# A change to a kernel

A Trainium2 kernel in raw Bass. Each change is traced through the code before it is run; then its result is given, and at the end why.

## The inputs

From the reference program:

~~~python
kernel_name = 'mk_xattn_ffn_d1_seqx_r8_75fbd6'
~~~

The reference program's inputs, by name, type and shape:

~~~text
x: float32 [2, 512, 128]
ctx_1024: float32 [2, 154, 128]
L0_xattn_ln_m_g: float32 [128]
L0_xattn_ln_m_b: float32 [128]
L0_xattn_ln_l_g: float32 [128]
L0_xattn_ln_l_b: float32 [128]
L0_xattn_Wq: float32 [128, 1024]
L0_xattn_Wkv: float32 [128, 2048]
L0_xattn_Wout: float32 [1024, 128]
L0_ffn_Wg: float32 [128, 8]
L0_ffn_W1: float32 [8, 128, 256]
L0_ffn_b1: float32 [8, 256]
L0_ffn_W2: float32 [8, 256, 128]
L0_ffn_b2: float32 [8, 128]
~~~

## The kernel

This version passes the check below. Parts that the changes do not touch are left out, as marked.

~~~python
from contextlib import ExitStack
import concourse.bass as bass
from concourse import mybir
F32 = mybir.dt.float32
F32R = mybir.dt.float32r
ALU = mybir.AluOpType
ACT = mybir.ActivationFunctionType
AX = mybir.AxisListType
P = 128
B, N, D = 2, 512, 128
M = 154
H, HD = 16, 64
PAIRS = H // 2
STEPS = PAIRS * B
J = N + M
# ... lines 16 to 21 stand in the diff
HC = HID // P
EPS = 1e-5
SCALE = HD ** -0.5
GROUPS = KT // 2
UNITS = 6
TURN = 32
RING = 8
# ... lines 29 to 47 stand in the diff
            return stack.enter_context(nc.sbuf_tensor(name, shape, dt))
        def ps(name, shape):
            return stack.enter_context(nc.psum_tensor(name, shape, F32))
        def sem(name):
            return stack.enter_context(nc.semaphore(name))
        x_tok = sb("x_tok", [P, B, QT, D])
        acc = x_tok
        ctx_tok = sb("ctx_tok", [CP, B, CT, D])
        rows = sb("rows", [E * HC + 4, P])
        cols = sb("cols", [P, E * HC + 4])
        ident = sb("ident", [P, P])
# ... lines 59 to 65 left out
        moments = sb("moments", [P, B, QT + CT, 2])
        var_eps = sb("var_eps", [P, B, QT + CT])
        rstd = sb("rstd", [P, B, QT + CT])
        normed = sb("normed", [P, B, QT + CT, D])
        kv_t = sb("kv_t", [P, B, J])
        kv_hi = sb("kv_hi", [P, B, J], F32R)
# ... lines 72 to 74 left out
        wqk_lo = sb("wqk_lo", [P, 2, 2, P], F32R)
        wv_raw = sb("wv_raw", [P, 2 * P])
        wv_hi = sb("wv_hi", [P, 2, 2 * P], F32R)
# ... lines 78 to 84 stand in the diff
        probs = sb("probs", [P, RING, 2, N])
        psum_acc = sb("psum_acc", [P, 2, 2, N])
        recips = sb("recips", [P, 2, N])
        o_t = sb("o_t", [P, B, PAIRS, N])
        wout_sb = sb("wout_sb", [P, PAIRS, D])
# ... lines 90 to 110 left out
        sc = ps("sc", [P, 2, 2, N])
        mx = ps("mx", [P, 2, N])
        pj = ps("pj", [P, N])
        o_ps = ps("o_ps", [P, N])
        first_k = [sc[:, 0, half, :] for half in range(2)]
        x1_ps = [mx[:, 0, :], o_ps[:, :]]
# ... lines 117 to 129 left out
        cols_ready = sem("cols_ready")
# ... lines 131 to 133 left out
        rstd_ready = sem("rstd_ready")
        normed_ready = sem("normed_ready")
        normed1_ready = sem("normed1_ready")
        norm_turned = sem("norm_turned")
        kv_ready = sem("kv_ready")
        kv_hi_ready = sem("kv_hi_ready")
        kv_lo_ready = sem("kv_lo_ready")
        wqk_hi_ready = sem("wqk_hi_ready")
        wqk_split = sem("wqk_split")
        wqk0_hi_ready = sem("wqk0_hi_ready")
        wqk0_split = sem("wqk0_split")
        wv0_hi_ready = sem("wv0_hi_ready")
        wv0_split = sem("wv0_split")
        wv_hi_ready = sem("wv_hi_ready")
        wv_split = sem("wv_split")
        q_ready = sem("q_ready")
        k_ready = sem("k_ready")
        v_ready = sem("v_ready")
        q_hi_done = sem("q_hi_done")
        q_lo_done = sem("q_lo_done")
        k_hi_done = sem("k_hi_done")
        k_lo_done = sem("k_lo_done")
        v_copied = sem("v_copied")
        mx_ready = sem("mx_ready")
        max_done = sem("max_done")
        neg_ready = sem("neg_ready")
        neg_turned = sem("neg_turned")
        row_done = sem("row_done")
# ... lines 162 to 167 left out
        sum_copied = sem("sum_copied")
        recip_done = sem("recip_done")
        o_norm = sem("o_norm")
        out_proj = sem("out_proj")
        x1_ready = sem("x1_ready")
# ... lines 173 to 176 left out
        x2_hi = sem("x2_hi")
        x2_lo = sem("x2_lo")
        logits_ready = sem("logits_ready")
        gate_sub = sem("gate_sub")
        gate_exp = sem("gate_exp")
        score_ready = sem("score_ready")
        score_turned = sem("score_turned")
        score_copied = sem("score_copied")
# ... lines 185 to 188 left out
        y_ready = sem("y_ready")
        acc_v = sem("acc_v")
        stored = sem("stored")
        block = stack.enter_context(nc.Block())
        wq_pair = wq.rearrange("d (r c) -> d r c", c=P)
# ... lines 194 to 202 stand in the diff
                sp.dma_start(x_tok[:, b], x[b].rearrange("(t p) d -> p t d", p=P)).then_inc(x_in[b], 16)
                if b == 0:
                    sp.dma_start(ctx_tok[:, :, :, :].rearrange("p b t d -> p (b t) d"),
                                 ctx_in.rearrange("b (t p) d -> p (b t) d", p=CP)).then_inc(ctx_loaded, 16)
            sp.dma_start(rows[0:E * HC, :], b1.rearrange("e (c p) -> (e c) p", p=P)).then_inc(rows_loaded, 16)
# ... lines 208 to 228 left out
            sp.dma_start(w2_sb[:, :, :], w2.rearrange("e (c p) d -> p (e c) d", p=P)).then_inc(tail_loaded, 16)
            sp.dma_start(wg_sb[:, :], wg).then_inc(tail_loaded, 16)
            sp.dma_start(b2_sb[:, :], b2).then_inc(tail_loaded, 16)
            for e in range(2):
                load_w1(e)
# ... lines 234 to 247 stand in the diff
                pe.matmul(out_ap, st_hi, mv_hi, start=True, stop=False)
                pe.matmul(out_ap, st_hi, mv_lo, start=False, stop=False)
                return pe.matmul(out_ap, st_lo, mv_hi, start=False, stop=True)
            def project_q(n, bank=pj):
                b, w = batch_of(n), pair_of(n) % 2
                three(bank[:, :], wqk_hi[:, w, 0, :], wqk_lo[:, w, 0, :], kv_hi[:, b, 0:N], kv_lo[:, b, 0:N]) \
                    .then_inc(q_ready, 1)
            def project_k(n, half, bank=pj):
# ... lines 256 to 270 stand in the diff
                pe.wait_ge(k_hi_done, 2 * n + (1 if u < QT else 2))
                tiles = [u] if u < QT else [2 * (u - QT), 2 * (u - QT) + 1]
# ... lines 273 to 285 stand in the diff
                    pe.wait_ge(q_lo_done, s + 1)
                    pe.wait_ge(k_lo_done, 2 * (s + 1))
                e = s * KT + kt
                if e >= 2:
                    pe.wait_ge(exp_done, e - 1)
                at = slice(kt * KP, (kt + 1) * KP)
                for k_part, q_part in ((0, 0), (0, 1), (1, 0)):
                    for h in range(2):
                        r = slice(h * HD, (h + 1) * HD)
                        pe.matmul(sc[0:KP, kt % 2, h, :], k_pair[r, s % QKB, k_part, at],
                                  q_pair[r, s % QKB, q_part, :], start=(k_part + q_part == 0), stop=False)
            def shift(s, g):
                if g == 0:
                    pe.wait_ge(row_done, s + 1)
                for n in range(4):
                    r = slice(n * TURN, (n + 1) * TURN)
                    mm = pe.matmul(sc[0:KP, n // 2, n % 2, :], ones_r[r, :], max_row[r, s % 2, :],
# ... lines 303 to 319 stand in the diff
                pe.wait_ge(added, (KT - 1) * (s + 1))
                for h in range(2):
                    mm = pe.matmul(bank[h * HD:(h + 1) * HD, :], ones[0:KP, :], psum_acc[0:KP, s % 2, h, :],
                                   start=True, stop=True)
                mm.then_inc(sum_ready, 1)
            pe.wait_ge(consts, 1)
            pe.wait_ge(rows_loaded, 16 * 5)
# ... lines 327 to 335 stand in the diff
                        at = slice((n - QT) * CP, (n - QT + 1) * CP)
                        mm = pe.transpose(bank[:, 1, at], normed[0:CP, b, n, :], ident[0:CP, 0:CP])
                    if n in (QT - 1, QT + CT - 1):
                        mm.then_inc(norm_turned, 1)
            turn_inputs(0, mx)
            pe.wait_ge(kv_lo_ready, 1)
            pe.wait_ge(wqk0_split, 1)
            project_q(0)
            project_k(0, 0, first_k[0])
# ... lines 345 to 417 stand in the diff
                        pe.wait_ge(v_copied, v_count(*v_thirds(s, 0)))
# ... lines 419 to 424 stand in the diff
                pv(s, 1)
# ... lines 426 to 437 stand in the diff
                if made:
                    lead(s + 2, 1)
                shift(s, 2)
                if made:
                    if s >= 1:
                        pe.wait_ge(sum_copied, s)
                    else:
                        pe.wait_ge(k_lo_done, 2 * (s + 2) + 1)
# ... lines 446 to 456 stand in the diff
                        if t == 0 and r == PAIRS - 1:
                            pe.wait_ge(o_norm, STEPS if b else STEPS - 2)
                        mm = pe.matmul(bank[:, t * P:(t + 1) * P], o_t[:, b, r, t * P:(t + 1) * P],
                                       wout_sb[:, r, :], start=(r == 0), stop=(r == PAIRS - 1))
# ... lines 461 to 467 stand in the diff
                    pe.wait_ge(sum_copied, STEPS - 1)
                for t in range(QT):
                    mm = pe.transpose(pj[:, t * P:(t + 1) * P], normed[:, b, t, :], ident[:, :])
                mm.then_inc(x2_turned, 1)
# ... lines 472 to 485 stand in the diff
            def bias_term(b):
                pe.wait_ge(score_copied, b + 1)
                pe.wait_ge(x2_lo, b + 1)
                for t in range(QT):
                    mm = pe.matmul(pj[:, t * P:(t + 1) * P], score_t[:, b, t * P:(t + 1) * P],
# ... lines 491 to 505 left out
            def expert_out(g):
                e = g % E
                if g >= 2:
                    pe.wait_ge(acc_v, QT * (g - 1))
                else:
                    pe.wait_ge(gate_sub if g else x1_ready, 1)
                pe.wait_ge(relu_done, HC * (g + 1))
                for t in range(QT):
                    for c in range(HC):
# ... lines 515 to 548 stand in the diff
        def _(act):
            act.dma_start(wqk_raw[:, 0, 0], wq_pair[:, 0]).then_inc(wqk_loaded[0], 16)
# ... lines 551 to 554 left out
            def q_high(n):
                act.wait_ge(q_ready, n + 1)
                act.activation(q_pair[:, n % QKB, 0, :], pj[:, :], ACT.Copy, scale=SCALE).then_inc(q_hi_done, 1)
            def k_high(n, half, bank=pj):
# ... lines 559 to 567 stand in the diff
                act.wait_ge(shifted, s * GROUPS + kt // 2 + 1)
                if e >= RING:
                    act.wait_ge(pv_done, e - RING + 1)
                    r = e - RING
                    act.wait_ge(added, (KT - 1) * (r // KT) + max(r % KT, 1))
                act.activation(probs[0:KP, e % RING, :, :], sc[0:KP, kt % 2, :, :], ACT.Exp).then_inc(exp_done, 1)
            def copy_output(s):
                act.wait_ge(pv_done, KT * (s + 1))
                act.copy(o_t[:, batch_of(s), pair_of(s), :], o_ps[:, :]).then_inc(o_copied, 1)
# ... lines 577 to 585 left out
            def inputs_high(b):
                for i, at in enumerate([slice(0, N), slice(N, J)]):
                    act.wait_ge(kv_ready, 2 * b + i + 1)
                    act.copy(kv_hi[:, b, at], kv_t[:, b, at]).then_inc(kv_hi_ready, 1)
            inputs_high(0)
            q_high(0)
            k_high(0, 0, first_k[0])
# ... lines 593 to 615 stand in the diff
                if made:
                    q_high(s + 2)
                exponent(s, 1)
                if s >= 1:
                    copy_output(s - 1)
# ... lines 621 to 625 left out
                if made:
                    k_high(s + 2, 0)
                exponent(s, 3)
                if s >= 1:
                    copy_sum(s - 1)
                exponent(s, 4)
# ... lines 632 to 645 stand in the diff
                    act.wait_ge(y_ready, (n - FR) // HC + 1)
                act.activation(relu_ring[:, n % FR, :], hid_ps[:, n % 4, :], ACT.Relu,
                               bias=cols[:, n % (E * HC):n % (E * HC) + 1]).then_inc(relu_done, 1)
            def copy_scores(b):
# ... lines 650 to 655 stand in the diff
                for c in range(HC):
# ... lines 657 to 667 stand in the diff
            own = [0]
            def chained(op):
# ... lines 670 to 679 left out
            def apply_norm(b, tiles):
                for n, tile in tiles:
                    r = tile.shape[0]
                    dve.tensor_scalar(normed[0:r, b, n, :], tile, moments[0:r, b, n, 0:1],
                                      rstd[0:r, b, n:n + 1], ALU.subtract, ALU.mult).then_inc(normed_ready, 1)
            def q_low(n):
                dve.wait_ge(q_hi_done, n + 1)
                dve.scalar_tensor_tensor(q_pair[:, n % QKB, 1, :], pj[:, :], SCALE,
                                         q_pair[:, n % QKB, 0, :].bitcast(F32),
                                         ALU.mult, ALU.subtract).then_inc(q_lo_done, 1)
            def k_low(n, half, bank=pj):
                dve.wait_ge(k_hi_done, 2 * n + half + 1)
# ... lines 692 to 708 stand in the diff
                for copy in range(2):
                    dve.tensor_reduce(neg_max[:, copy, :, 0:QT], part_max[:, :, :, :].rearrange("p a h t -> p h t a"),
                                      AX.X, ALU.min).then_inc(neg_ready, 1)
# ... lines 712 to 718 stand in the diff
                dve.wait_ge(exp_done, e + 1)
                dve.wait_ge(added, (KT - 1) * s + kt - 1)
                dve.tensor_tensor(psum_acc[0:KP, s % 2, :, :], psum_acc[0:KP, s % 2, :, :],
                                  probs[0:KP, e % RING, :, :], ALU.add).then_inc(added, 1)
            def reciprocal(s, c):
                dve.wait_ge(sum_copied, s + 1)
                at = recips[:, s % 2, c * P:(c + 1) * P]
                dve.reciprocal(at, at).then_inc(recip_done, 1)
            chained(dve.memset(moments[:, :, :, :], 1.0))
            dve.memset(neg_max[:, :, :, :], 0.0)
            def input_tiles(b):
                return [(t, x_tok[:, b, t, :]) for t in range(QT)] + \
                       [(QT + t, ctx_tok[:, b, t, :]) for t in range(CT)]
# ... lines 732 to 750 left out
            inputs_gained(0, mx)
            dve.wait_ge(wqk0_hi_ready, 1)
            dve.tensor_tensor(wqk_lo[:, 0, :, :], wqk_raw[:, 0, :, :], wqk_hi[:, 0, :, :].bitcast(F32),
                              ALU.subtract).then_inc(wqk0_split, 1)
            for i, at in enumerate([slice(0, N), slice(N, J)]):
# ... lines 756 to 808 stand in the diff
            def x1_and_moments(b, bank):
                dve.wait_ge(out_proj, b + 1)
                dve.tensor_tensor(acc[:, b].rearrange("p t d -> p (t d)"), bank,
                                  x_tok[:, b].rearrange("p t d -> p (t d)"), ALU.add).then_inc(x1_ready, 1)
                dve.wait_ge(x1_ready, b + 1)
# ... lines 814 to 816 left out
            def norm_x1(b):
                dve.wait_ge(rstd_ready, B + b + 1)
                apply_norm(b, [(t, acc[:, b, t, :]) for t in range(QT)])
# ... lines 820 to 829 left out
            def gate_end(b):
# ... lines 831 to 845 left out
                chained(dve.scalar_tensor_tensor(g_top[:, b], g_rank[:, b], float(TOPK), g_prob[:, b],
                                                 ALU.is_lt, ALU.mult))
                chained(dve.tensor_reduce(g_tsum[:, b, :], g_top[:, b], AX.X, ALU.add))
                chained(dve.reciprocal(g_trec[:, b, :], g_tsum[:, b, :]))
                dve.tensor_tensor(score[:, b], g_top[:, b],
                                  g_trec[:, b, :].unsqueeze(2).to_broadcast([P, QT, E]), ALU.mult) \
# ... lines 852 to 857 stand in the diff
            def add_expert(g):
                b, e = g // E, g % E
                dve.wait_ge(y_ready, g + 1)
# ... lines 861 to 889 stand in the diff
        def _(pool):
            pool.memset(ident[:, :], 0.0).then_inc(setup_p, 1)
# ... lines 892 to 903 left out
            def split_qk(p):
# ... lines 905 to 909 left out
                pool.tensor_tensor(wqk_lo[:, p % 2, :, :], wqk_raw[:, p % 2, :, :],
                                   wqk_hi[:, p % 2, :, :].bitcast(F32), ALU.subtract).then_inc(wqk_split, 1)
            for b in range(B):
                pool.wait_ge(var_ready, 2 * (b + 1))
                pool.tensor_tensor(rstd[:, b, :], var_eps[:, b, :], half_power[:, :], ALU.pow) \
# ... lines 915 to 929 stand in the diff
                                   ALU.subtract).then_inc(kv_lo_ready, 1)
# ... lines 931 to 937 stand in the diff
                                   ALU.subtract).then_inc(wv_split, 1)
            def split_w1(e):
# ... lines 940 to 944 left out
            def gather(s, kt):
                e = s * KT + kt
                pool.wait_ge(exp_done, e + 1)
                if kt == 1:
                    if s >= 2:
                        pool.wait_ge(sum_ready, s - 1)
                    first = probs[0:KP, (e - 1) % RING, :, :]
                else:
                    pool.wait_ge(added, (KT - 1) * s + kt - 1)
                    first = psum_acc[0:KP, s % 2, :, :]
                pool.tensor_tensor(psum_acc[0:KP, s % 2, :, :], first, probs[0:KP, e % RING, :, :], ALU.add) \
                    .then_inc(added, 1)
            def normalise(s):
                pool.wait_ge(o_copied, s + 1)
                pool.wait_ge(recip_done, RC * (s + 1))
# ... lines 960 to 973 stand in the diff
                    normalise(s - 2)
# ... lines 975 to 982 stand in the diff
                    normalise(STEPS - 1)
                pool.wait_ge(var_ready, 2 * B + b + 1)
                pool.tensor_tensor(rstd[:, b, 0:QT], var_eps[:, b, 0:QT], half_power[:, 0:QT], ALU.pow) \
                    .then_inc(rstd_ready, 1)
# ... lines 987 to 1004 left out
~~~

## The check

Each version is built for the chip and then run in the instruction-level simulator with its race detector on. The run must end, and the outputs must be finite and agree with the reference within bounds. A version can fail by a data race, a semaphore race, a deadlock, NaN or inf, wrong values, a read of memory that it has not written, or a refusal by the build. The simulator fills memory that was never written with NaN and refuses most reads of bytes that still belong to an earlier tile.

## Change 1, to the kernel above

~~~diff
--- before.py
+++ after.py
@@ -16,6 +16,8 @@
 QT = N // P
 KT = 6
 KP = J // KT
+KW = 4 * KP
+KR = J - KW
 CT = 2
 CP = M // CT
 E, HID, TOPK = 8, 256, 2
@@ -29,19 +31,20 @@
 QKB = 3
 RC = 4
 FR = 6
+NORMED0 = 2 * QT + CT
 def pair_of(s):
     return 2 * (s // 4) + s % 2
 def batch_of(s):
     return s // 2 % 2
 def v_thirds(s, sub):
-    j, b = s // 4 + 1, batch_of(s)
-    if j >= PAIRS // 2 or sub == 2:
+    n = s // 2 + 1
+    if n >= STEPS // 2 or sub == 2:
         return None
     if s % 2 == 0:
-        return j, b, sub
-    return (j, b, 2) if sub == 1 else None
-def v_count(j, b, third):
-    return (j * B + b) * 3 + third + 1
+        return n, sub
+    return (n, 2) if sub == 1 else None
+def v_count(n, third):
+    return n * 3 + third + 1
 def xattn_moe(nc, x, ctx_in, g_m, b_m, g_l, b_l, wq, wkv, wout, wg, w1, b1, w2, b2, out):
     with ExitStack() as stack:
         def sb(name, shape, dt=F32):
@@ -78,7 +81,7 @@
         wv_lo = sb("wv_lo", [P, 2, 2 * P], F32R)
         q_pair = sb("q_pair", [P, QKB, 2, N], F32R)
         k_pair = sb("k_pair", [P, QKB, 2, J], F32R)
-        v_sb = sb("v_sb", [P, 2, B, KT, 2 * P])
+        v_sb = sb("v_sb", [P, 2, KT, 2 * P])
         part_max = sb("part_max", [P, 2, 2, QT])
         neg_max = sb("neg_max", [P, 2, 2, TURN])
         max_row = sb("max_row", [P, 2, N], F32R)
@@ -194,9 +197,9 @@
         wkv_pair = wkv.rearrange("d (r c) -> d r c", c=P)
         wkv_two = wkv.rearrange("d (r c) -> d r c", c=2 * P)
         def k_cols(part):
-            return slice(N, J) if part else slice(0, N)
+            return slice(KW, J) if part else slice(0, KW)
         def k_width(part):
-            return J - N if part else N
+            return KR if part else KW
         @block.sync
         def _(sp):
             for b in range(B):
@@ -234,14 +237,17 @@
             for s in range(STEPS):
                 if s % 4 < 2 and pair_of(s) + 2 < PAIRS:
                     load_qk(pair_of(s) + 2)
-                if s % 4 == 1 and s // 4 + 2 < PAIRS // 2:
+                if s % 4 == 2 and s // 4 + 2 < PAIRS // 2:
                     load_v(s // 4 + 2)
                 if s >= 4 and s - 2 < E:
                     load_w1(s - 2)
-            for b in range(B):
-                sp.wait_ge(acc_v, QT * E * (b + 1))
-                sp.dma_start(out[b].rearrange("(t p) d -> p t d", p=P), acc[:, b]).then_inc(stored, 16)
-            sp.wait_ge(stored, 16 * B)
+            sp.wait_ge(acc_v, QT * E)
+            sp.dma_start(out[0].rearrange("(t p) d -> p t d", p=P), acc[:, 0]).then_inc(stored, 16)
+            for t in range(0, QT, 2):
+                sp.wait_ge(acc_v, QT * (B * E - 1) + t + 2)
+                sp.dma_start(out[1].rearrange("(t p) d -> p t d", p=P)[:, t:t + 2], acc[:, 1, t:t + 2]) \
+                  .then_inc(stored, 16)
+            sp.wait_ge(stored, 16 * 3)
         @block.tensor
         def _(pe):
             def three(out_ap, st_hi, st_lo, mv_hi, mv_lo):
@@ -256,15 +262,16 @@
                 b, w = batch_of(n), pair_of(n) % 2
                 three(bank[:, 0:k_width(half)], wqk_hi[:, w, 1, :], wqk_lo[:, w, 1, :], kv_hi[:, b, k_cols(half)],
                       kv_lo[:, b, k_cols(half)]).then_inc(k_ready, 1)
-            def project_v(j, b, third, bank=pj):
+            def project_v(n, third, bank=pj):
+                b, w = n % B, n // B % 2
                 for i in range(2):
                     kt = third * 2 + i
                     at = slice(kt * KP, (kt + 1) * KP)
                     mm = three(bank[0:KP, i * 2 * P:(i + 1) * 2 * P], kv_hi[:, b, at], kv_lo[:, b, at],
-                               wv_hi[:, j % 2, :], wv_lo[:, j % 2, :])
+                               wv_hi[:, w, :], wv_lo[:, w, :])
                 mm.then_inc(v_ready, 1)
-            def lead(n, u):
-                if n * UNITS + u > 0:
+            def lead(n, u, banks=mx):
+                if n * UNITS + u > 0 and banks is mx:
                     pe.wait_ge(max_done, n * UNITS + u)
                 if u == 0:
                     pe.wait_ge(q_hi_done, n + 1)
@@ -273,13 +280,13 @@
                 for i, t in enumerate(tiles):
                     for h in range(2):
                         r = slice(h * HD, (h + 1) * HD)
-                        to = mx[:, h, :] if u < QT else mx[:, h, i * M:(i + 1) * M]
+                        to = banks[:, h, 0:KW] if u < QT else banks[:, h, i * KR:(i + 1) * KR]
                         mm = pe.matmul(to, q_pair[r, n % QKB, 0, t * P:(t + 1) * P],
                                        k_pair[r, n % QKB, 0, k_cols(u >= QT)], start=True, stop=True)
                 mm.then_inc(mx_ready, 1)
             def turn_max(n):
                 pe.wait_ge(neg_ready, 2 * (n + 1))
-                pe.transpose(pj[:, 0:P], neg_max[:, :, :, :].rearrange("p a h c -> p (a h c)"), ident[:, :]) \
+                pe.transpose(mx[:, 0, 0:P], neg_max[:, :, :, :].rearrange("p a h c -> p (a h c)"), ident[:, :]) \
                   .then_inc(neg_turned, 1)
             def dots(s, kt):
                 if kt == 0:
@@ -303,17 +310,16 @@
                                    start=False, stop=True)
                 mm.then_inc(shifted, 1)
             def pv(s, kt):
-                p, b = pair_of(s), batch_of(s)
-                j = p // 2
+                p = pair_of(s)
                 if kt == 0:
-                    pe.wait_ge(v_copied, v_count(j, b, 2))
+                    pe.wait_ge(v_copied, v_count(s // 2, 2))
                     if s >= 1:
                         pe.wait_ge(o_copied, s)
                 e = s * KT + kt
                 pe.wait_ge(exp_done, e + 1)
                 for h in range(2):
                     at = (p % 2) * P + h * HD
-                    mm = pe.matmul(o_ps[h * HD:(h + 1) * HD, :], v_sb[0:KP, j % 2, b, kt, at:at + HD],
+                    mm = pe.matmul(o_ps[h * HD:(h + 1) * HD, :], v_sb[0:KP, s // 2 % 2, kt, at:at + HD],
                                    probs[0:KP, e % RING, h, :], start=(kt == 0), stop=(kt == KT - 1))
                 mm.then_inc(pv_done, 1)
             def total(s, bank=pj):
@@ -327,9 +333,13 @@
             pe.transpose(o_ps[:, 0:E * HC + 4], rows[:, :], ident[0:E * HC + 4, 0:E * HC + 4]) \
               .then_inc(cols_turned, 1)
             def turn_inputs(b, bank):
-                normalised = normed1_ready if b else normed_ready
                 for n in range(QT + CT):
-                    pe.wait_ge(normalised, n + 1)
+                    if b == 0:
+                        pe.wait_ge(normed_ready, n + 1)
+                    elif n < QT:
+                        pe.wait_ge(normed_ready, QT + CT + n + 1)
+                    else:
+                        pe.wait_ge(normed1_ready, n - QT + 1)
                     if n < QT:
                         mm = pe.transpose(bank[:, 0, n * P:(n + 1) * P], normed[:, b, n, :], ident[:, :])
                     else:
@@ -345,73 +355,76 @@
             pe.wait_ge(kv_lo_ready, 2)
             project_k(0, 1, first_k[1])
             lead(0, 0)
-            turn_inputs(1, sc[:, 1])
-            pe.wait_ge(cols_ready, 1)
-            pe.wait_ge(wv0_split, 1)
-            project_v(0, 0, 0, o_ps)
-            lead(0, 1)
+            lead(0, 1, sc[:, 1])
+            pe.wait_ge(max_done, 1)
+            lead(0, 2)
             pe.wait_ge(q_lo_done, 1)
             pe.wait_ge(wqk_split, 1)
             project_q(1)
-            lead(0, 2)
-            pe.wait_ge(k_lo_done, 1)
-            project_k(1, 0, first_k[0])
-            lead(0, 3)
+            pe.wait_ge(max_done, 2)
+            lead(0, 3, sc[:, 1])
+            pe.wait_ge(cols_ready, 1)
+            pe.wait_ge(wv0_split, 1)
+            project_v(0, 0, o_ps)
             pe.wait_ge(k_lo_done, 2)
-            project_k(1, 1, first_k[1])
+            turn_inputs(1, sc[:, 0])
+            pe.wait_ge(max_done, 3)
+            lead(0, 4)
             pe.wait_ge(v_copied, 1)
-            project_v(0, 0, 1, o_ps)
-            lead(0, 4)
+            project_v(0, 1, o_ps)
+            pe.wait_ge(max_done, 4)
+            lead(0, 5, sc[:, 1])
+            pe.wait_ge(v_copied, 2)
+            project_v(0, 2, o_ps)
+            pe.wait_ge(kv_ready, 2 * B)
+            dots(0, 0)
+            pe.wait_ge(max_done, 5)
+            project_k(1, 1, mx[:, 1])
+            pe.wait_ge(v_copied, 3)
+            project_k(1, 0, o_ps)
+            turn_max(0)
+            pe.wait_ge(max_done, 6)
+            dots(0, 1)
+            shift(0, 0)
+            pe.wait_ge(k_lo_done, 4)
+            lead(1, 0)
+            pe.wait_ge(kv_lo_ready, 2 * B)
             pe.wait_ge(q_lo_done, 2)
-            project_v(0, 0, 2, pj)
-            lead(0, 5)
-            pe.wait_ge(v_copied, 2)
-            pe.wait_ge(kv_lo_ready, 2 * B)
-            project_v(0, 1, 0, o_ps)
-            pe.wait_ge(v_copied, 3)
-            turn_max(0)
-            lead(1, 0)
-            pe.wait_ge(v_copied, 4)
-            project_v(0, 1, 1, o_ps)
+            project_q(2)
             lead(1, 1)
-            pe.wait_ge(v_copied, 5)
-            project_v(0, 1, 2, o_ps)
-            pe.wait_ge(kv_ready, 2 * B)
-            pe.wait_ge(k_lo_done, 4)
-            for s in range(STEPS):
-                nxt, made = s + 1 < STEPS, s + 2 < STEPS
-                if nxt:
+            pe.wait_ge(q_lo_done, 3)
+            project_v(1, 0)
+            lead(1, 2)
+            for s in range(STEPS - 1):
+                made = s + 2 < STEPS
+                if s >= 1:
                     lead(s + 1, 2)
-                dots(s, 0)
-                dots(s, 1)
-                if nxt:
+                    dots(s, 0)
+                    dots(s, 1)
                     lead(s + 1, 3)
-                shift(s, 0)
-                if made:
-                    if s % 4 in (2, 3):
-                        pe.wait_ge(wqk_split, pair_of(s + 2))
-                    pe.wait_ge(row_done, s + 1)
-                    project_q(s + 2)
-                if s >= 1:
+                    shift(s, 0)
+                    if made:
+                        if s % 4 in (2, 3):
+                            pe.wait_ge(wqk_split, pair_of(s + 2))
+                        pe.wait_ge(k_lo_done, 2 * (s + 2))
+                        project_q(s + 2)
                     pv(s - 1, 4)
                     pv(s - 1, 5)
-                if v_thirds(s, 0):
-                    if s % 4 == 0:
-                        pe.wait_ge(wv_split, s // 4 + 1)
-                    pe.wait_ge(q_lo_done, s + 3)
-                    project_v(*v_thirds(s, 0))
-                if nxt:
-                    lead(s + 1, 4)
+                    if v_thirds(s, 0):
+                        if s % 4 == 2:
+                            pe.wait_ge(wv_split, s // 4 + 1)
+                        pe.wait_ge(q_lo_done, s + 3)
+                        project_v(*v_thirds(s, 0))
+                lead(s + 1, 4 if s >= 1 else 3)
                 dots(s, 2)
                 dots(s, 3)
-                if nxt:
-                    lead(s + 1, 5)
+                lead(s + 1, 5 if s >= 1 else 4)
                 shift(s, 1)
                 if v_thirds(s, 1):
                     if s >= 1:
                         pe.wait_ge(o_copied, s)
                     else:
-                        pe.wait_ge(v_copied, 6)
+                        pe.wait_ge(k_lo_done, 4)
                     project_v(*v_thirds(s, 1), o_ps)
                 if made:
                     if v_thirds(s, 0):
@@ -419,6 +432,10 @@
                     else:
                         pe.wait_ge(q_lo_done, s + 3)
                     project_k(s + 2, 0)
+                if s == 0:
+                    lead(1, 5)
+                if s >= 1:
+                    turn_max(s + 1)
                 if v_thirds(s, 1):
                     pe.wait_ge(v_copied, v_count(*v_thirds(s, 1)))
                 pv(s, 0)
@@ -426,12 +443,11 @@
                 if s >= 1:
                     if made:
                         pe.wait_ge(k_lo_done, 2 * (s + 2) + 1)
-                    else:
-                        pe.wait_ge(row_done, s + 1)
                     total(s - 1)
-                if s == STEPS - 1:
-                    break
+                else:
+                    turn_max(s + 1)
                 if made:
+                    pe.wait_ge(row_done, s + 2)
                     lead(s + 2, 0)
                 dots(s, 4)
                 dots(s, 5)
@@ -446,11 +462,6 @@
                     project_k(s + 2, 1)
                 pv(s, 2)
                 pv(s, 3)
-                if made:
-                    pe.wait_ge(k_lo_done, 2 * (s + 3))
-                else:
-                    pe.wait_ge(sum_copied, s)
-                turn_max(s + 1)
             def out_project(b, bank, tiles):
                 for t in tiles:
                     for r in range(PAIRS):
@@ -461,7 +472,7 @@
                 if t == QT - 1:
                     mm.then_inc(out_proj, 1)
             def turn_x2(b):
-                pe.wait_ge(normed_ready, QT + CT + QT * (b + 1))
+                pe.wait_ge(normed_ready, NORMED0 + QT * (b + 1))
                 if b:
                     pe.wait_ge(acc_ready, 1)
                 else:
@@ -472,14 +483,14 @@
             def logits(b):
                 pe.wait_ge(x2_copied, b + 1)
                 if b:
-                    pe.wait_ge(x1_ready, 2)
+                    pe.wait_ge(score_copied, 1)
                 for t in range(QT):
                     mm = pe.matmul(logits_ps[b][:, t * E:(t + 1) * E], kv_t[:, b, t * P:(t + 1) * P], wg_sb[:, :],
                                    start=True, stop=True)
                 mm.then_inc(logits_ready, 1)
             def turn_scores(b):
                 pe.wait_ge(score_ready, b + 1)
-                pe.wait_ge(gate_sub if b else sum_copied, 2 if b else STEPS)
+                pe.wait_ge(gate_sub if b else x1_ready, 2)
                 for t in range(QT):
                     mm = pe.transpose(o_ps[0:E, t * P:(t + 1) * P], score[:, b, t, :], ident[:, :])
                 mm.then_inc(score_turned, 1)
@@ -515,34 +526,51 @@
                         mm = pe.matmul(mx[:, g % 2, t * P:(t + 1) * P],
                                        relu_ring[:, (g * HC + c) % FR, t * P:(t + 1) * P],
                                        w2_sb[:, e * HC + c, :], start=(c == 0), stop=(c == HC - 1))
+                    if g == B * E - 1 and t < QT - 1:
+                        mm.then_inc(y_ready, 1)
                 mm.then_inc(y_ready, 1)
+            s = STEPS - 1
+            dots(s, 0)
+            dots(s, 1)
+            shift(s, 0)
+            pv(s - 1, 4)
+            pv(s - 1, 5)
+            dots(s, 2)
+            dots(s, 3)
+            shift(s, 1)
             pe.wait_ge(tail_loaded, 16 * 4)
-            pe.wait_ge(max_done, UNITS * STEPS)
+            pe.wait_ge(row_done, STEPS)
             out_project(0, x1_ps[0], range(QT))
-            dots(STEPS - 1, 4)
-            dots(STEPS - 1, 5)
-            shift(STEPS - 1, 2)
-            for kt in range(2, KT):
-                pv(STEPS - 1, kt)
+            pv(s, 0)
+            pv(s, 1)
+            pe.wait_ge(sum_copied, s - 1)
+            total(s - 1)
+            dots(s, 4)
+            dots(s, 5)
+            shift(s, 2)
+            pv(s, 2)
+            pv(s, 3)
             turn_x2(0)
+            pv(s, 4)
+            pv(s, 5)
             logits(0)
             for g in range(B * E):
                 hidden(g)
                 if g == 0:
                     pe.wait_ge(o_copied, STEPS)
-                    total(STEPS - 1, o_ps)
-                if g % E == 1:
-                    turn_scores(g // E)
+                    total(s, o_ps)
                 if g >= 1:
                     expert_out(g - 1)
-                if g % E == 1:
+                if g == 2:
+                    pe.wait_ge(sum_copied, STEPS)
+                    out_project(1, x1_ps[1], range(QT))
+                if g % E == 3:
+                    turn_scores(g // E)
+                if g % E == 4:
                     bias_term(g // E)
-                if g == 2:
-                    pe.wait_ge(score_copied, 1)
-                    out_project(1, x1_ps[1], range(QT))
-                if g == 5:
+                if g == 6:
                     turn_x2(1)
-                if g == 6:
+                if g == 7:
                     logits(1)
             expert_out(B * E - 1)
         @block.scalar
@@ -559,9 +587,9 @@
                 act.wait_ge(k_ready, 2 * n + half + 1)
                 act.copy(k_pair[:, n % QKB, 0, k_cols(half)], bank[:, 0:k_width(half)]) \
                    .then_inc(k_hi_done, 1)
-            def copy_v(j, b, third, bank=pj):
-                act.wait_ge(v_ready, v_count(j, b, third))
-                act.copy(v_sb[0:KP, j % 2, b, third * 2:third * 2 + 2].rearrange("p k c -> p (k c)"),
+            def copy_v(n, third, bank=pj):
+                act.wait_ge(v_ready, v_count(n, third))
+                act.copy(v_sb[0:KP, n % 2, third * 2:third * 2 + 2].rearrange("p k c -> p (k c)"),
                          bank[0:KP, :]).then_inc(v_copied, 1)
             def exponent(s, kt):
                 e = s * KT + kt
@@ -593,23 +621,21 @@
             k_high(0, 1, first_k[1])
             act.wait_ge(wv_loaded, 16)
             act.copy(wv_hi[:, 0, :], wv_raw[:, :]).then_inc(wv0_hi_ready, 1)
+            q_high(1)
+            copy_v(0, 0, o_ps)
             g = E * HC
             act.wait_ge(norm_turned, 3)
-            act.activation(kv_t[:, 1, 0:N], sc[:, 1, 0, :], ACT.Identity, bias=cols[:, g + 1:g + 2],
+            act.activation(kv_t[:, 1, 0:N], sc[:, 0, 0, :], ACT.Identity, bias=cols[:, g + 1:g + 2],
                            scale=cols[:, g:g + 1]).then_inc(kv_ready, 1)
             act.wait_ge(norm_turned, 4)
-            act.activation(kv_t[:, 1, N:J], sc[:, 1, 1, 0:M], ACT.Identity, bias=cols[:, g + 3:g + 4],
+            act.activation(kv_t[:, 1, N:J], sc[:, 0, 1, 0:M], ACT.Identity, bias=cols[:, g + 3:g + 4],
                            scale=cols[:, g + 2:g + 3]).then_inc(kv_ready, 1)
-            copy_v(0, 0, 0, o_ps)
+            copy_v(0, 1, o_ps)
             inputs_high(1)
-            q_high(1)
-            k_high(1, 0, first_k[0])
-            k_high(1, 1, first_k[1])
-            copy_v(0, 0, 1, o_ps)
-            copy_v(0, 0, 2, pj)
-            copy_v(0, 1, 0, o_ps)
-            copy_v(0, 1, 1, o_ps)
-            copy_v(0, 1, 2, o_ps)
+            copy_v(0, 2, o_ps)
+            act.wait_ge(k_ready, 4)
+            act.copy(k_pair[:, 1, 0, k_cols(1)], mx[:, 1, 0:KR]).then_inc(k_hi_done, 1)
+            act.copy(k_pair[:, 1, 0, k_cols(0)], o_ps[:, 0:KW]).then_inc(k_hi_done, 1)
             for s in range(STEPS):
                 made = s + 2 < STEPS
                 exponent(s, 0)
@@ -632,14 +658,14 @@
                 if made:
                     k_high(s + 2, 1)
                 exponent(s, 5)
-            copy_output(STEPS - 1)
             def gate_exp_of(b):
                 act.wait_ge(gate_sub, b + 1)
                 act.activation(g_exp[:, b], g_sub[:, b], ACT.Exp).then_inc(gate_exp, 1)
             def copy_x2(b):
                 act.wait_ge(x2_turned, b + 1)
+                act.copy(kv_hi[:, b, 0:N], pj[:, :]).then_inc(x2_hi, 1)
+                act.wait_ge(x2_lo, b + 1)
                 act.copy(kv_t[:, b, 0:N], pj[:, :]).then_inc(x2_copied, 1)
-                act.copy(kv_hi[:, b, 0:N], pj[:, :]).then_inc(x2_hi, 1)
             def relu(n):
                 act.wait_ge(hid_ready, n + 1)
                 if n >= FR:
@@ -650,6 +676,7 @@
                 act.wait_ge(score_turned, b + 1)
                 act.copy(score_t[:, b, :], o_ps[0:E, :]).then_inc(score_copied, 1)
             copy_x2(0)
+            copy_output(STEPS - 1)
             gate_exp_of(0)
             act.wait_ge(added, (KT - 1) * (STEPS - 1) + 1)
             for g in range(B * E):
@@ -657,11 +684,11 @@
                     relu(g * HC + c)
                 if g == 0:
                     copy_sum(STEPS - 1, o_ps)
-                if g % E == 1:
+                if g % E == 4:
                     copy_scores(g // E)
-                if g == 5:
+                if g == 6:
                     copy_x2(1)
-                if g == 6:
+                if g == 7:
                     gate_exp_of(1)
         @block.vector
         def _(dve):
@@ -692,17 +719,17 @@
                 at = k_cols(half)
                 dve.tensor_tensor(k_pair[:, n % QKB, 1, at], bank[:, 0:k_width(half)],
                                   k_pair[:, n % QKB, 0, at].bitcast(F32), ALU.subtract).then_inc(k_lo_done, 1)
-            def reduce_max(n, u):
+            def reduce_max(n, u, banks=mx):
                 dve.wait_ge(mx_ready, n * UNITS + u + 1)
                 if u == 0 and n >= 1:
                     dve.wait_ge(neg_ready, 2 * n)
                 if u < QT:
-                    dve.tensor_reduce(part_max[:, 0, :, u], mx[:, :, :], AX.X, ALU.max, negate=True) \
+                    dve.tensor_reduce(part_max[:, 0, :, u], banks[:, :, 0:KW], AX.X, ALU.max, negate=True) \
                        .then_inc(max_done, 1)
                 else:
                     t = 2 * (u - QT)
                     dve.tensor_reduce(part_max[:, 1, :, t:t + 2],
-                                      mx[:, :, 0:2 * M].rearrange("p h (t m) -> p h t m", m=M), AX.X, ALU.max,
+                                      banks[:, :, 0:2 * KR].rearrange("p h (t m) -> p h t m", m=KR), AX.X, ALU.max,
                                       negate=True).then_inc(max_done, 1)
             def join_max(n):
                 dve.wait_ge(max_done, UNITS * (n + 1))
@@ -712,7 +739,7 @@
             def spread_max(n):
                 dve.wait_ge(neg_turned, n + 1)
                 dve.tensor_tensor(max_row[:, n % 2, :].rearrange("p (t c) -> p t c", t=QT),
-                                  pj[:, 0:P].unsqueeze(1).to_broadcast([P, QT, P]),
+                                  mx[:, 0, 0:P].unsqueeze(1).to_broadcast([P, QT, P]),
                                   sel[:, :].unsqueeze(2).to_broadcast([P, QT, P]), ALU.mult).then_inc(row_done, 1)
             def gather(s, kt):
                 e = s * KT + kt
@@ -756,53 +783,59 @@
                 dve.wait_ge(kv_hi_ready, i + 1)
                 dve.tensor_tensor(kv_lo[:, 0, at], kv_t[:, 0, at], kv_hi[:, 0, at].bitcast(F32),
                                   ALU.subtract).then_inc(kv_lo_ready, 1)
+            dve.wait_ge(rstd_ready, 2)
+            apply_norm(1, input_tiles(1)[0:QT])
             reduce_max(0, 0)
             q_low(0)
-            dve.wait_ge(wv0_hi_ready, 1)
-            dve.tensor_tensor(wv_lo[:, 0, :], wv_raw[:, :], wv_hi[:, 0, :].bitcast(F32),
-                              ALU.subtract).then_inc(wv0_split, 1)
-            reduce_max(0, 1)
+            reduce_max(0, 1, sc[:, 1])
             k_low(0, 0, first_k[0])
+            k_low(0, 1, first_k[1])
             reduce_max(0, 2)
-            k_low(0, 1, first_k[1])
-            reduce_max(0, 3)
-            q_low(1)
+            reduce_max(0, 3, sc[:, 1])
             reduce_max(0, 4)
-            reduce_max(0, 5)
+            reduce_max(0, 5, sc[:, 1])
             join_max(0)
-            k_low(1, 0, first_k[0])
             dve.wait_ge(sel_ready, 1)
             spread_max(0)
-            reduce_max(1, 0)
-            k_low(1, 1, first_k[1])
-            reduce_max(1, 1)
-            for s in range(STEPS):
-                nxt, made = s + 1 < STEPS, s + 2 < STEPS
-                if nxt:
+            dve.wait_ge(k_hi_done, 4)
+            dve.tensor_tensor(k_pair[:, 1, 1, k_cols(1)], mx[:, 1, 0:KR], k_pair[:, 1, 0, k_cols(1)].bitcast(F32),
+                              ALU.subtract).then_inc(k_lo_done, 1)
+            q_low(1)
+            dve.tensor_tensor(k_pair[:, 1, 1, k_cols(0)], o_ps[:, 0:KW], k_pair[:, 1, 0, k_cols(0)].bitcast(F32),
+                              ALU.subtract).then_inc(k_lo_done, 1)
+            for u in range(2):
+                reduce_max(1, u)
+            for s in range(STEPS - 1):
+                made = s + 2 < STEPS
+                if s >= 1:
                     reduce_max(s + 1, 2)
                     reduce_max(s + 1, 3)
                 if made:
                     q_low(s + 2)
                 if s >= 2:
+                    reciprocal(s - 2, 1)
                     reciprocal(s - 2, 2)
-                if nxt:
-                    reduce_max(s + 1, 4)
-                    reduce_max(s + 1, 5)
-                    join_max(s + 1)
-                if made:
+                if s == 0:
+                    reduce_max(1, 2)
+                    reduce_max(1, 3)
+                reduce_max(s + 1, 4)
+                if s == 0:
                     k_low(s + 2, 0)
+                reduce_max(s + 1, 5)
+                join_max(s + 1)
+                if made and s >= 1:
+                    k_low(s + 2, 0)
+                spread_max(s + 1)
                 if s >= 2:
                     reciprocal(s - 2, 3)
-                if s == STEPS - 1:
-                    break
                 if made:
                     reduce_max(s + 2, 0)
                     reduce_max(s + 2, 1)
                     k_low(s + 2, 1)
                 if s >= 1:
                     reciprocal(s - 1, 0)
-                    reciprocal(s - 1, 1)
-                spread_max(s + 1)
+            for c in range(1, RC):
+                reciprocal(STEPS - 3, c)
             for c in range(RC):
                 reciprocal(STEPS - 2, c)
             gather(STEPS - 1, 3)
@@ -852,6 +885,7 @@
                    .then_inc(score_ready, 1)
             def add_bias(b):
                 dve.wait_ge(bias_ready, b + 1)
+                dve.wait_ge(acc_v, QT * (E * b + 3))
                 dve.tensor_tensor(acc[:, b].rearrange("p t d -> p (t d)"), pj[:, :],
                                   acc[:, b].rearrange("p t d -> p (t d)"), ALU.add).then_inc(acc_ready, 1)
                 dve.wait_ge(acc_ready, b + 1)
@@ -861,29 +895,31 @@
                 if e >= 1:
                     dve.wait_ge(acc_v, QT * g)
                 for t in range(QT):
+                    if g == B * E - 1 and t >= 1:
+                        dve.wait_ge(y_ready, g + 1 + t)
                     dve.scalar_tensor_tensor(acc[:, b, t, :], mx[:, g % 2, t * P:(t + 1) * P],
                                              score[:, b, t, e:e + 1], acc[:, b, t, :], ALU.mult, ALU.add) \
                        .then_inc(acc_v, 1)
             x1_and_moments(0, x1_ps[0])
+            norm_x1(0)
             gather(STEPS - 1, 4)
-            norm_x1(0)
             gather(STEPS - 1, 5)
             split_x2(0)
             gate_start(0)
-            gate_end(0)
             for c in range(RC):
                 reciprocal(STEPS - 1, c)
+            gate_end(0)
             for g in range(B * E):
-                if g % E == 0:
+                add_expert(g)
+                if g % E == 2:
                     add_bias(g // E)
-                add_expert(g)
                 if g == 1:
                     x1_and_moments(1, x1_ps[1])
                 if g == 2:
                     norm_x1(1)
-                if g == 4:
+                if g == 5:
                     split_x2(1)
-                if g == 5:
+                if g == 6:
                     gate_start(1)
                     gate_end(1)
         @block.gpsimd
@@ -915,15 +951,16 @@
                     .then_inc(rstd_ready, 1)
             split_qk(1)
             pool.wait_ge(rstd_ready, B)
-            for n in range(QT + CT):
-                tile = x_tok[:, 1, n, :] if n < QT else ctx_tok[:, 1, n - QT, :]
-                r = tile.shape[0]
-                pool.tensor_scalar(normed[0:r, 1, n, :], tile, moments[0:r, 1, n, 0:1],
-                                   rstd[0:r, 1, n:n + 1], ALU.subtract, ALU.mult).then_inc(normed1_ready, 1)
+            for n in range(QT, QT + CT):
+                pool.tensor_scalar(normed[0:CP, 1, n, :], ctx_tok[:, 1, n - QT, :], moments[0:CP, 1, n, 0:1],
+                                   rstd[0:CP, 1, n:n + 1], ALU.subtract, ALU.mult).then_inc(normed1_ready, 1)
             pool.wait_ge(consts, 3)
             pool.tensor_tensor(sel4[:, 0:2, :], sel4[:, 0:2, :], sel4[:, 2:4, :], ALU.add).then_inc(setup_p, 1)
             pool.wait_ge(setup_p, 5)
             pool.tensor_tensor(sel[:, :], sel4[:, 0, :], sel4[:, 1, :], ALU.add).then_inc(sel_ready, 1)
+            pool.wait_ge(wv0_hi_ready, 1)
+            pool.tensor_tensor(wv_lo[:, 0, :], wv_raw[:, :], wv_hi[:, 0, :].bitcast(F32), ALU.subtract) \
+                .then_inc(wv0_split, 1)
             for i, at in enumerate([slice(0, N), slice(N, J)]):
                 pool.wait_ge(kv_hi_ready, 2 + i + 1)
                 pool.tensor_tensor(kv_lo[:, 1, at], kv_t[:, 1, at], kv_hi[:, 1, at].bitcast(F32),
@@ -931,7 +968,7 @@
             def split_v(j):
                 pool.wait_ge(wv_loaded, 16 * (j + 1))
                 if j >= 2:
-                    pool.wait_ge(v_copied, v_count(j - 2, 1, 2))
+                    pool.wait_ge(v_copied, v_count(2 * j - 3, 2))
                 pool.tensor_copy(wv_hi[:, j % 2, :], wv_raw[:, :]).then_inc(wv_hi_ready, 1)
                 pool.wait_ge(wv_hi_ready, j)
                 pool.tensor_tensor(wv_lo[:, j % 2, :], wv_raw[:, :], wv_hi[:, j % 2, :].bitcast(F32),
@@ -960,14 +997,12 @@
                 o = o_t[:, batch_of(s), pair_of(s), :]
                 pool.tensor_tensor(o, o, recips[:, s % 2, :], ALU.mult).then_inc(o_norm, 1)
             split_v(1)
-            for s in range(STEPS):
+            for s in range(STEPS - 1):
                 gather(s, 1)
                 gather(s, 2)
-                if s == STEPS - 1:
-                    break
                 if s % 4 in (1, 2) and s // 4 + 1 < PAIRS // 2:
                     split_qk(2 * (s // 4) + 2 + (s % 4 == 2))
-                if s % 4 == 1 and s // 4 + 2 < PAIRS // 2:
+                if s % 4 == 3 and s // 4 + 2 < PAIRS // 2:
                     split_v(s // 4 + 2)
                 gather(s, 3)
                 if s >= 2:
@@ -975,8 +1010,11 @@
                 gather(s, 4)
                 if s >= 4 and s - 4 < E:
                     split_w1(s - 4)
+                if s == STEPS - 2:
+                    normalise(s - 1)
                 gather(s, 5)
-            normalise(STEPS - 3)
+            gather(STEPS - 1, 1)
+            gather(STEPS - 1, 2)
             normalise(STEPS - 2)
             for b in range(B):
                 if b:
~~~

### Trace

1. Hunks in order.
 - Constants: `KW = 4 * KP` = 444, `KR` = 222, `NORMED0` = 10. `v_thirds` and `v_count` are now indexed by n = s//2.
 - `v_sb` becomes `[P, 2, KT, 2 * P]`. `k_cols` splits at 444.
 - SP: `load_v` moves to s%4 == 2; output of batch 1 goes in two stores.
 - PE helpers: `project_v(n, third)`, `lead(n, u, banks)`, and `turn_max` into `mx[:, 0]`.
 - PE prologue and steady loop are reordered over `sc`, `mx`, `pj`, `o_ps`; the last step is peeled. The tail moves gate, bias and x2 work, and `expert_out(15)` increments `y_ready` per tile.
 - ACT: prologue order, `copy_x2` order, tail indices.
 - DVE: batch 1 norm, reduction banks, earlier `spread_max`, `add_bias` at g%8 == 2, per-tile waits in the last `add_expert`.
 - Pool: ctx-only norm, `wv0_split`, `split_v` timing, normalise order.

2. Shapes. A unit with u < 4 writes 444 fp32 per bank. Units 4 and 5 write 2 * 222 = 444. Each is below 512. `project_k(0, 0)` needs columns 0:444, inside the first `kv_lo` chunk; half 1 needs 444:666 and follows `kv_lo_ready` 2. Closed.

3. Is a V slot overwritten early? Group n serves steps 2n and 2n+1 in slot n%2. At s=2, `project_v(2, 0)` follows `pv(1, 5)` on PE, and the Trainium skill's TensorE page says matmuls complete in program order. `copy_v` waits on that later `v_ready`, so slot 0 is free. `split_v(2)` at Pool s=3 waits `v_count(1, 2)` = 6, the last use of `wv_hi` slot 0. PE at s=6 waits `wv_split` 2. Closed.

4. Prologue banks. `lead(0,1)`, `(0,3)` and `(0,5)` use `sc[:, 1]`; the explicit waits are `max_done` 2 and 4. `lead(0,2)` and `(0,4)` wait 2 and 4 inside. Each count is reachable, because the preceding lead is already issued. `turn_inputs(1, sc[:, 0])` reuses the `first_k` banks after `k_lo_done` 2. `dots(0,0)` waits `kv_ready` 4, and `dots(0,1)` waits `max_done` 6. Closed.

5. K for n=1 is copied in reverse order, half 1 from `mx[:, 1]` and half 0 from `o_ps`. Could `lead(1,0)` accept `k_hi_done` 3 with half 0 missing? PE waits `k_lo_done` 4 first, and DVE waited `k_hi_done` 4. `project_k(1, 1, mx[:, 1])` follows `max_done` 5, the last read of that bank. `turn_max(0)` is in the other `mx` bank. Closed.

6. Step 0 for deadlock. DVE does `q_low(2)` before `reduce_max(1,2)`. ACT reaches `q_high(2)` after `exponent(0,0)`, whose shift is issued. PE issues `lead(1,3)`, dots 2 and 3, `lead(1,4)`, `shift(0,1)`, V, `project_k(2,0)`, `lead(1,5)`. DVE reduces unit 4 before `k_low(2,0)`, so `max_done` 11 arrives. `turn_max(1)` needs `neg_ready` 4, and `lead(2,0)` needs `row_done` 2. No cycle.

7. Middle trip s=5. `project_q(7)` waits `k_lo_done` 14, the last consumer of `project_k(6,1)` in `pj`. `turn_max(6)` follows `project_k(7,0)`, and DVE does `join_max(6)`, `k_low(7,0)`, `spread_max(6)`. `row_done` 7 guards `lead(7,0)` in `mx`. `max_row` slot 0 was read by `shift(4,2)`, issued before the transpose whose `neg_turned` releases the writer. Closed.

8. Steps 14 and 15. `total(13)` has lost its `row_done` wait. Is `pj` still being read? `lead(15,3)` waits `max_done` 93, an increment later on DVE than `k_low(15,1)`; the Trainium skill gives VectorE a strict FIFO, and `lead(15,4)` needs `k_hi_done` 32 for ACT. `total(14)` waits `sum_copied` 14. Pool's `normalise(13)` needs 56 reciprocals; the loop and its epilogue supply them. It gives `out_project(0)` its `o_norm` 14. Nothing there waits on later PE work.

9. x2. `copy_x2` now waits `x2_lo` between its two `pj` reads. The body of `split_x2` is left out; `bias_term` guarding `pj` with `x2_lo` fits a split that reads `pj`. `turn_x2(0)` waits 14 = 10 + 4, matching 6 + 4 + 4 increments. `score_copied` from ACT follows the kv_t copy, so `bias_term` is covered.

10. Tail counts. `turn_scores(0)` at g=3 waits `x1_ready` 2, produced after `add_expert(1)`, whose output is issued at g=2. `bias_term(0)` at g=4 waits a copy that ACT reaches after relu of g=4. `add_bias(0)` waits `acc_v` 12. `turn_x2(1)` at g=6 waits 18 and `acc_ready` 1; `split_x2(1)` follows `add_expert(5)`, whose `expert_out(5)` precedes that turn. Logits 1 at g=7 wait `score_copied` 1. No cycle.

11. Last expert, g=15. PE writes `mx[:, g % 2, t * P:(t + 1) * P]`, all four tiles in `mx[:, 1]`, one 2 KiB bank. After t=0 comes `mm.then_inc(y_ready, 1)`, giving 16, and PE goes straight on to t=1, 2, 3 with no wait. DVE has `dve.wait_ge(y_ready, g + 1)` = 16, then reads `mx[:, 1, 0:128]` in `scalar_tensor_tensor`.
 Does anything keep PE out of that bank during the read? The `t >= 1` waits at 17, 18 and 19 hold DVE for its data only. PE's sole gates are `acc_v` 56 and `relu_done` 32, both before t=0. Bytes are disjoint, yet bank and all four quadrants are the same. The Trainium skill's PSUM page says a TensorE write and a VectorE read on one bank and quadrant collide even on disjoint columns, and asks for guards by bank. Previously the single increment after all four tiles separated them. This access is unordered, and PE still has six matmuls to run when DVE is released.

12. Stores. The first waits `acc_v` 32; the batch 1 pairs wait 62 and 64, and the total is 48. `acc` tiles are final there. Closed.

13. Weighing. Slots, counts and the peeled step close. What remains is the `mx[:, 1]` overlap of PE writes with DVE reads in the last expert, present on ordinary schedules because PE does not pause. Values would be right if only bytes counted, so the forecast rests on bank-level checking: a PSUM bank conflict reported as a race.

Verdict before the run: it fails with a data race (chance of passing: 30 in 100).

### Result

The version failed with a data race.

~~~text
RaceCondition: Single-core race (core 0)
READ(o_t) without proper synchronization with prior op WRITE(o_t) which is Pool instruction #145, but this READ is only synchronized with Pool instructions through #141.
Prior Instruction I-4638 :  PL TensorTensor wait:S[recip_done]>=52 out=[dt.float32@o_t_set+3072:[[8192, 128], [1, 512]]] in=[dt.float32@o_t_set+3072:[[8192, 128], [1, 512]], dt.float32@recips_set:[[1024, 128], [1, 512]]] op=AluOpType.mult  update:S[o_norm]++1
Current Instruction I-2291 :  PE Matmult out=[dt.float32@mx_set:[[1024, 128], [1, 128]]] in=[dt.float32@wout_sb_set+768:[[1024, 128], [1, 128]], dt.float32@o_t_set+3072:[[8192, 128], [1, 128]]] start_tensor_calc=False stop_tensor_calc=False tile_size=(128, 128) tile_position=(0, 0) 
~~~

## Trying a fix

The write waits `recip_done` 52 = RC * 13, so it is `normalise(12)`; offset 3072 = 6 * N is batch 0, pair 6. The PE read is `out_project(0)` at r = 6, t = 0. Its `o_norm` wait of 14 stands only at r = 7, one matmul too late. The change moved `out_project(0)` before `total(14)`, whose `added` wait of 75 used to cover Pool through `gather(14, 5)`, past that write. `total(13)` proves only `normalise(11)`. The existing wait must come before pair 6 is read; one place mends both batches.

The same slip, a cover lost by reordering, stands in `add_expert`. For e = 0 it reads `score`; `add_bias`, which waited through `score_ready` and `bias_ready`, used to precede it. Now only `y_ready` does, which follows neither `gate_end(0)` nor, for g = 8, `gate_end(1)`. It needs `score_ready`.

~~~diff
--- before.py
+++ after.py
@@ -466,5 +466,5 @@
                 for t in tiles:
                     for r in range(PAIRS):
-                        if t == 0 and r == PAIRS - 1:
+                        if t == 0 and r == PAIRS - 2:
                             pe.wait_ge(o_norm, STEPS if b else STEPS - 2)
                         mm = pe.matmul(bank[:, t * P:(t + 1) * P], o_t[:, b, r, t * P:(t + 1) * P],
@@ -895,4 +895,6 @@
                 if e >= 1:
                     dve.wait_ge(acc_v, QT * g)
+                else:
+                    dve.wait_ge(score_ready, b + 1)
                 for t in range(QT):
                     if g == B * E - 1 and t >= 1:
~~~

`o_norm` 14 now precedes pairs 6 and 7, and 16 does for batch 1. No signal leaves PE between the old and new places, so no cycle is added. `score_ready` is raised by `gate_end`, earlier on DVE than each e = 0 expert, so it is reachable. Left open is the last expert, where PE writes and DVE reads share `mx[:, 1]`; a bank-level check could report it next, as could a fault in left-out lines. Chance of passing: 72 in 100.

The patched version failed with a data race.

~~~text
PsumBankConflict: PSUM bank conflict (core 0): DVE READ(mx) and the earlier PE WRITE(mx) both use PSUM bank 5, partitions 0-31, and nothing orders them: the earlier instruction is PE instruction #1885 and engine DVE is only synchronized with PE instructions through #1879. Two engines may not access one 2048-byte PSUM bank within the same 32-partition quadrant at the same time, reads included and whether or not their bytes overlap (here partitions 0-127 on PE and 0-127 on DVE): the bank is one single-ported RAM per partition and the hardware does not arbitrate. On trn2 the NEFF runs to completion and NRT reports TRAINIUM_NC_ERROR_TYPE_PSUM_COLLISION (NRT_EXEC_COMPLETED_WITH_ERR, code 1004), a colliding read can return corrupted data and a colliding Activation or DVE write is mostly dropped; measured for every pairing of a PE write, an Activation read or write and a DVE read or write in one block, clean across quadrants and across banks. Order the two with a semaphore wait, or put them on different banks. (neuron-cc's scheduler fences such pairs, in a pass concourse does not run; Tile 
~~~

### A second try, on top of the first

The first fault is gone; step 11's, left open by the first patch, now shows. Bank 5 is `mx[:, 1]`, since `sc` takes banks 0 to 3 and `mx` 4 and 5. At g = 15 the `y_ready` increment after tile 0 is PE #1879; tiles 1 to 3 with HC = 2 are six more matmuls, #1880 to #1885. DVE, released at 16, reads tile 0 while PE may write up to #1885 in that bank.

Waits alone would make PE and DVE take turns there, against the per-tile hand-over, so each tile gets its own bank. Expert 14 may still be read in `mx[:, 0]`. `pj`, `o_ps` and `sc[:, 0, 0]` are free: `acc_v` 56 follows `add_bias(1)`, `bias_term(1)` waited `score_copied` 2, and `relu_done` 32 ends ACT's `hid_ps` reads, likely in `sc`.

~~~diff
--- before.py
+++ after.py
@@ -118,4 +118,7 @@
         first_k = [sc[:, 0, half, :] for half in range(2)]
         x1_ps = [mx[:, 0, :], o_ps[:, :]]
+        def y_at(g, t):
+            banks = [mx[:, g % 2, :], pj[:, :], o_ps[:, :], sc[:, 0, 0, :]]
+            return banks[t if g == B * E - 1 else 0][:, t * P:(t + 1) * P]
         logits_ps = [mx[:, 1, :], o_ps]
         hid_ps = sc[:, :, :, :].rearrange("p a b n -> p (a b) n")
@@ -524,5 +527,5 @@
                 for t in range(QT):
                     for c in range(HC):
-                        mm = pe.matmul(mx[:, g % 2, t * P:(t + 1) * P],
+                        mm = pe.matmul(y_at(g, t),
                                        relu_ring[:, (g * HC + c) % FR, t * P:(t + 1) * P],
                                        w2_sb[:, e * HC + c, :], start=(c == 0), stop=(c == HC - 1))
@@ -900,5 +903,5 @@
                     if g == B * E - 1 and t >= 1:
                         dve.wait_ge(y_ready, g + 1 + t)
-                    dve.scalar_tensor_tensor(acc[:, b, t, :], mx[:, g % 2, t * P:(t + 1) * P],
+                    dve.scalar_tensor_tensor(acc[:, b, t, :], y_at(g, t),
                                              score[:, b, t, e:e + 1], acc[:, b, t, :], ALU.mult, ALU.add) \
                        .then_inc(acc_v, 1)
~~~

At g = 15 each DVE read follows the increment of its tile, and PE writes no later tile into that bank. Other experts keep their addresses, and no semaphore count changes. The three borrowed banks have their last readers ordered before `expert_out(15)`. The risk is a left-out reader of `pj`, `o_ps` or `sc`, or another conflict not yet reported; the message concerns the last PE matmul, which makes an earlier one less likely. Chance of passing: 90 in 100.

The patched version passed the check.

The runs confirm that the `o_t` race and the `mx` bank conflict are gone; the patched version was not run on a chip. No run tested the `score_ready` wait alone. The patch cures both reported faults and keeps the per-tile hand-over. The moved wait is wider than r = 6 needs: it asks for 14 or 16, where 13 or 15 would do. The first try's "one place mends both batches" is too broad, since pair 6 of batch 1 was already covered: `turn_x2(0)` waits for `norm_x1(0)`, which waits for `rstd_ready` 3, and Pool raises that after `normalise(14)`. The second try called it likely that `hid_ps` lies in `sc`; the context line `hid_ps = sc[:, :, :, :].rearrange("p a b n -> p (a b) n")` of the last diff shows that it does.

## Why change 1 failed

A cross-engine read needs a wait that covers the write; the first message states it. Before the change, the `added` wait in `total(14)` did this for pair 6, by way of Pool's queue order. The Trainium skill's overview says engines synchronise only through semaphores, so a chip could multiply unnormalised data.

The second fault has the rule of the skill's PSUM page: order by bank and quadrant, not by bytes. The single increment after all four tiles did that before.

The trace in hindsight. The trace reached a data race, but by a fault that was not the first reported. Step 13's "What remains is the `mx[:, 1]` overlap" is false, since the r = 6 read of `o_t` also remained, and so is its "the peeled step close". Step 8 checked `o_norm` 14, which then stood at r = 7, one matmul too late, and missed the lost `added` 75.

Step 11 holds: once the first fault was mended, the run reported that overlap as a PSUM bank conflict. The patched version gives each tile of the last expert its own bank.

Step 10 missed that `add_expert(0)` reads `score` right after `gate_end(0)` with no `score_ready` wait; no run reported this. Step 9 rested partly on the left-out body of `split_x2`.

To carry over. When a block moves earlier past another block's wait, list every buffer it reads or writes and check which wait covers each loop index, including those accessed before the block's own wait. When one signal over a PSUM bank is split into one per tile, also check that no later write can meet a read in the same bank and quadrant.
